# Reordered start-up loads and weight splits, with the first expert's load cut in two

A Trainium2 kernel in raw Bass, reviewed for correctness before it was run.

## The reference

~~~python
import numpy as np
import jax
import jax.numpy as jnp
def _softmax(x, axis=-1):
    return jax.nn.softmax(x, axis=axis)
def _gelu(x):
    return jax.nn.gelu(x, approximate=True)
def _silu(x):
    return jax.nn.silu(x)
def _sigmoid(x):
    return jax.nn.sigmoid(x)
def _layernorm(x, axis=-1, eps=1e-05):
    m = jnp.mean(x, axis=axis, keepdims=True)
    v = jnp.var(x, axis=axis, keepdims=True)
    return (x - m) / jnp.sqrt(v + eps)
def _scatter_add(tgt, idx, src, axis=0):
    return tgt.at[idx].add(src)
def _segment_sum(src, seg, n):
    return jax.ops.segment_sum(src, seg, n)
kernel_name = 'mk_cond_resid_d1_seqx_r2_4b7b71'
def setup_inputs(seed: int=0):
    np.random.seed(seed)
    _w = jnp.asarray
    def _rec_inputs():
        import jax
        import jax.numpy as jnp
        _rk = jax.random.key(seed)
        x = -0.000125 + 0.9999 * jax.random.normal(jax.random.fold_in(_rk, 1), (16, 512, 512), jnp.float32)
        _lenS = 512 - jax.random.randint(jax.random.fold_in(_rk, 7), (16,), 0, max(1, 512 // 4) + 1, jnp.int32)
        _lenS2 = 512 - jax.random.randint(jax.random.fold_in(_rk, 8), (16,), 0, max(1, 512 // 4) + 1, jnp.int32)
        itok_B_0_7 = jax.random.randint(jax.random.fold_in(_rk, 11), (16,), 0, 8, jnp.int32)
        return (x, itok_B_0_7)
    x, itok_B_0_7 = _rec_inputs()
    def _L0_cond_setup():
        import jax, jax.numpy as jnp
        import numpy as np
        IN, HID, OUT, PART, E = (512, 2048, 512, 128, 8)
        B, N = (16, 1024)
        key = jax.random.key(seed)
        ks = jax.random.split(key, 8)
        s1 = 1.0 / np.sqrt(IN)
        s2 = 1.0 / np.sqrt(HID)
        return {'x': jax.random.normal(ks[0], (B, N, IN), dtype=jnp.float32), 'indices': jax.random.randint(ks[1], (B,), 0, E, dtype=jnp.int64), 'W1': jax.random.uniform(ks[2], (IN, HID), jnp.float32, -s1, s1), 'b1': jax.random.uniform(ks[3], (HID,), jnp.float32, -s1, s1), 'W2': jax.random.uniform(ks[4], (HID, OUT - PART), jnp.float32, -s2, s2), 'b2': jax.random.uniform(ks[5], (OUT - PART,), jnp.float32, -s2, s2), 'We': jax.random.uniform(ks[6], (E, HID, PART), jnp.float32, -s2, s2), 'be': jax.random.uniform(ks[7], (E, PART), jnp.float32, -s2, s2)}
    _L0_cond_all = _L0_cond_setup()
    _L0_cond_in = {k: v for k, v in _L0_cond_all.items() if k in ('W1', 'b1', 'W2', 'b2', 'We', 'be')}
    del _L0_cond_all
    return {'x': x, 'itok_B_0_7': itok_B_0_7, 'L0_cond_W1': _L0_cond_in['W1'], 'L0_cond_b1': _L0_cond_in['b1'], 'L0_cond_W2': _L0_cond_in['W2'], 'L0_cond_b2': _L0_cond_in['b2'], 'L0_cond_We': _L0_cond_in['We'], 'L0_cond_be': _L0_cond_in['be']}
def reference(x, itok_B_0_7, L0_cond_W1, L0_cond_b1, L0_cond_W2, L0_cond_b2, L0_cond_We, L0_cond_be):
    import jax
    import jax.numpy as jnp
    def _L0_cond_ref(x, indices, W1, b1, W2, b2, We, be):
        import jax, jax.numpy as jnp
        import numpy as np
        IN, HID, OUT, PART, E = (512, 2048, 512, 128, 8)
        B, N = (16, 1024)
        h = jax.nn.gelu(jnp.einsum('bni,ih->bnh', x, W1) + b1, approximate=False)
        shared_x = jnp.einsum('bnh,ho->bno', h, W2) + b2
        We_sel = We[indices]
        be_sel = be[indices]
        expert_x = jnp.einsum('bnh,bhp->bnp', h, We_sel) + be_sel[:, None, :]
        return jnp.concatenate([shared_x, expert_x], axis=-1)
    x = x + _L0_cond_ref(x, itok_B_0_7, L0_cond_W1, L0_cond_b1, L0_cond_W2, L0_cond_b2, L0_cond_We, L0_cond_be)
    return x
_drawn_inputs = setup_inputs
def setup_inputs(seed=0):
    import zlib
    import numpy as np
    out = dict(_drawn_inputs(seed))
    spreads = {}
    factors = {'L0_cond_b1': 6.363, 'L0_cond_b2': 4.872, 'L0_cond_be': 8.0}
    for name, (base, spread) in spreads.items():
        noise = np.random.default_rng([zlib.crc32(name.encode()), seed]).standard_normal(out[name].shape)
        drawn = base * np.exp(spread * noise) if base else spread * noise
        out[name] = jnp.asarray(drawn.astype(out[name].dtype))
    for name, factor in factors.items():
        out[name] = (out[name] * factor).astype(out[name].dtype)
    return out
~~~

## The kernel before

This version passed the check below.

~~~python
from contextlib import ExitStack
import concourse.bass as bass
from concourse import mybir
P = 128
B, N, IN, HID, OUT = 16, 512, 512, 2048, 512
PART, E = 128, 8
SHARED = OUT - PART
KC = IN // P
HT = HID // P
OT = OUT // P
ST = SHARED // P
WCOLS = IN + SHARED
W_RING = 4
H_BANKS = 4
HF_RING = 2
H_RING = 3
LAG = 2
WARM = 10
EG = 4
GT = HT // EG
EARLY_W = W_RING + LAG + GT
F32 = mybir.dt.float32
F32R = mybir.dt.float32r
BF16 = mybir.dt.bfloat16
ALU = mybir.AluOpType
ACT = mybir.ActivationFunctionType
def build(nc, x, idx, w, we, b1, b2, be, out):
    with ExitStack() as ctx:
        def sb(name, shape, dt):
            return ctx.enter_context(nc.sbuf_tensor(name, shape, dt))
        def sem(name):
            return ctx.enter_context(nc.semaphore(name))
        w_hi = sb("w_hi", [P, HT, WCOLS], F32R)
        w_lo = sb("w_lo", [P, HT, WCOLS], F32R)
        e_hi = sb("e_hi", [P, EG, GT * PART], F32R)
        e_lo = sb("e_lo", [P, EG, GT * PART], F32R)
        w_raw = sb("w_raw", [P, W_RING, WCOLS], F32)
        e_raw = sb("e_raw", [P, EG, GT * PART], F32)
        x_raw = sb("x_raw", [P, 2, KC, N], F32)
        x_hi = sb("x_hi", [P, KC, N], F32R)
        x_lo = sb("x_lo", [P, KC, N], F32R)
        h_f32 = sb("h_f32", [P, HF_RING, N], F32)
        h_hi = sb("h_hi", [P, H_RING, N], F32R)
        h_lo = sb("h_lo", [P, H_RING, N], F32R)
        out_sb = sb("out_sb", [P, OT, N], F32)
        b1_sb = sb("b1_sb", [P, HT], F32)
        b2_sb = sb("b2_sb", [P, ST], F32)
        be_sb = sb("be_sb", [P, 2], F32)
        warm = sb("warm", [P, N], BF16)
        gelu_warm = sb("gelu_warm", [P, 1], F32)
        h_ps = ctx.enter_context(nc.psum_tensor("h_ps", [P, H_BANKS, N], F32))
        out_ps = ctx.enter_context(nc.psum_tensor("out_ps", [P, OT, N], F32))
        first_x_loaded = [sem(f"first_x_loaded{k}") for k in range(KC)]
        x_loaded = [sem("x_loaded_even"), sem("x_loaded_odd")]
        w_loaded = [sem(f"w_loaded{r}") for r in range(W_RING)]
        first_w2_loaded = sem("first_w2_loaded")
        e_loaded = sem("e_loaded")
        biases_loaded = sem("biases_loaded")
        out_stored = [sem(f"out_stored{o}") for o in range(OT)]
        warm_zeroed = sem("warm_zeroed")
        x_hi_done = sem("x_hi_done")
        x_lo_done = sem("x_lo_done")
        w_hi_done = sem("w_hi_done")
        w_lo_done = sem("w_lo_done")
        e_hi_done = sem("e_hi_done")
        e_lo_done = sem("e_lo_done")
        h_hi_done = sem("h_hi_done")
        h_lo_done = sem("h_lo_done")
        layer1_done = sem("layer1_done")
        layer2_done = sem("layer2_done")
        out_summed = sem("out_summed")
        out_ready = sem("out_ready")
        block = ctx.enter_context(nc.Block())
        def x_full(b, par):
            return 8 * b + 8 * par
        @block.sync
        def _(sp):
            def load_w(m):
                if m >= W_RING:
                    sp.wait_ge(w_lo_done, m - W_RING + 2)
                sp.dma_start(w_raw[:, m % W_RING, :], w[m]).then_inc(w_loaded[m % W_RING], 16)
            def load_x(b, par):
                sp.dma_start(x_raw[:, par], x[bass.ds(b, 1)].rearrange("a p k n -> (a p) k n")).then_inc(x_loaded[par], 16)
            def expert_of(b):
                return sp.value_load(idx[0:1, bass.ds(b, 1)], min_val=0, max_val=E - 1)
            def load_expert(e, par):
                sp.dma_start(e_raw[:, :, :],
                             we[bass.ds(e, 1)].rearrange("a p (g n) -> (a p) g n", g=EG)).then_inc(e_loaded, 16)
                sp.dma_start(be_sb[:, par:par + 1],
                             be[bass.ds(e, 1)].rearrange("a p n -> (a p) n")).then_inc(e_loaded, 16)
            def store(b):
                for o in range(OT):
                    sp.wait_ge(out_ready, OT * b + o + 1)
                    sp.dma_start(out[bass.ds(b, 1), o].rearrange("a p n -> (a p) n"),
                                 out_sb[:, o, :]).then_inc(out_stored[o], 16)
            sp.dma_start(x_raw[:, 0, 0], x[0, :, 0]).then_inc(first_x_loaded[0], 16)
            sp.dma_start(w_raw[:, 0, :IN], w[0, :, :IN]).then_inc(w_loaded[0], 16)
            for k in range(1, KC):
                sp.dma_start(x_raw[:, 0, k], x[0, :, k]).then_inc(first_x_loaded[k], 16)
            sp.dma_start(b1_sb[:, :], b1).then_inc(biases_loaded, 16)
            sp.dma_start(w_raw[:, 0, IN:], w[0, :, IN:]).then_inc(first_w2_loaded, 16)
            load_w(1)
            load_expert(expert_of(0), 0)
            for m in range(2, W_RING):
                load_w(m)
            sp.dma_start(b2_sb[:, :], b2).then_inc(biases_loaded, 16)
            for m in range(W_RING, EARLY_W):
                load_w(m)
            e = expert_of(1)
            sp.wait_ge(e_lo_done, EG)
            load_expert(e, 1)
            for m in range(EARLY_W, HT):
                load_w(m)
            load_x(1, 1)
            store(0)
            with sp.Fori(0, B // 2 - 1) as pair:
                for par in (1, 0):
                    b = 2 * pair + 2 - par
                    sp.wait_ge(out_ready, OT * b)
                    load_x(b + 1, 1 - par)
                    e = expert_of(b + 1)
                    sp.wait_ge(e_lo_done, EG * b + EG)
                    load_expert(e, 1 - par)
                    store(b)
            store(B - 1)
            for o in range(OT):
                sp.wait_ge(out_stored[o], 16 * B)
        @block.scalar
        def _(act):
            def x_split(b, par, k):
                if isinstance(b, int) and b == 0:
                    act.wait_ge(first_x_loaded[k], 16)
                elif k == 0:
                    act.wait_ge(x_loaded[par], x_full(b, par))
                    act.wait_ge(layer1_done, HT * b)
                nc.scalar.activation(x_hi[:, k], x_raw[:, par, k], ACT.Copy).then_inc(x_hi_done, 1)
            def w_split(m, c=slice(0, WCOLS)):
                if c.start:
                    act.wait_ge(first_w2_loaded, 16)
                else:
                    act.wait_ge(w_loaded[m % W_RING], 16 * (m // W_RING + 1))
                nc.scalar.activation(w_hi[:, m, c], w_raw[:, m % W_RING, c], ACT.Copy).then_inc(w_hi_done, 1)
            def e_split(b, g, first=False):
                act.wait_ge(e_loaded, 32 * b + 32)
                if not first:
                    if g < EG - 1:
                        act.wait_ge(layer2_done, (HT - 1) * (b - 1) + GT * (g + 1))
                    else:
                        act.wait_ge(out_summed, OT * b)
                nc.scalar.activation(e_hi[:, g], e_raw[:, g], ACT.Copy).then_inc(e_hi_done, 1)
            def gelu(b, m):
                act.wait_ge(layer1_done, HT * b + m + 1)
                if m >= HF_RING:
                    act.wait_ge(h_lo_done, HT * b + m - HF_RING + 1)
                if m >= H_RING:
                    act.wait_ge(layer2_done, (HT - 1) * b + m - H_RING + 1)
                bank, bias = h_ps[:, m % H_BANKS], b1_sb[:, m:m + 1]
                nc.scalar.activation(h_f32[:, m % HF_RING], bank, ACT.Gelu, bias=bias)
                nc.scalar.activation(h_hi[:, m % H_RING], bank, ACT.Gelu, bias=bias).then_inc(h_hi_done, 1)
            def batch(b, par, first=False, last=False):
                for m in range(HT):
                    gelu(b, m)
                    if first and m + LAG + 1 < HT:
                        w_split(m + LAG + 1)
                    if first and m in (1, 2):
                        e_split(b, m, first=True)
                    if m == 3:
                        e_split(b, EG - 1, first=first)
                    if m > 3 and m % GT == 3 and not last:
                        e_split(b + 1, m // GT - 1)
                if not last:
                    for k in range(KC):
                        x_split(b + 1, 1 - par, k)
            act.wait_ge(warm_zeroed, 1)
            nc.scalar.activation(gelu_warm[:, :], warm[:, 0:1], ACT.Gelu)
            x_split(0, 0, 0)
            w_split(0, slice(0, IN))
            for k in range(1, KC):
                x_split(0, 0, k)
            w_split(0, slice(IN, WCOLS))
            w_split(1)
            e_split(0, 0, first=True)
            w_split(2)
            act.wait_ge(biases_loaded, 32)
            batch(0, 0, first=True)
            with act.Fori(0, B // 2 - 1) as pair:
                batch(2 * pair + 1, 1)
                batch(2 * pair + 2, 0)
            batch(B - 1, 1, last=True)
        @block.vector
        def _(dve):
            def x_split(b, par, k):
                dve.wait_ge(x_hi_done, KC * b + k + 1)
                nc.vector.tensor_tensor(x_lo[:, k], x_raw[:, par, k], x_hi[:, k].bitcast(F32),
                                        ALU.subtract).then_inc(x_lo_done, 1)
            def w_split(m, c=slice(0, WCOLS)):
                dve.wait_ge(w_hi_done, 1 if c.stop == IN else m + 2)
                nc.vector.tensor_tensor(w_lo[:, m, c], w_raw[:, m % W_RING, c], w_hi[:, m, c].bitcast(F32),
                                        ALU.subtract).then_inc(w_lo_done, 1)
            def e_split(b, g):
                dve.wait_ge(e_hi_done, EG * b + g + 1)
                nc.vector.tensor_tensor(e_lo[:, g], e_raw[:, g], e_hi[:, g].bitcast(F32),
                                        ALU.subtract).then_inc(e_lo_done, 1)
            def h_split(b, m):
                dve.wait_ge(h_hi_done, HT * b + m + 1)
                nc.vector.tensor_tensor(h_lo[:, m % H_RING], h_f32[:, m % HF_RING],
                                        h_hi[:, m % H_RING].bitcast(F32), ALU.subtract).then_inc(h_lo_done, 1)
            def finish(b, par, first=False):
                for o in range(OT):
                    dve.wait_ge(out_summed, OT * b + o + 1)
                    if not first:
                        dve.wait_ge(out_stored[o], 16 * b)
                    bias = b2_sb[:, o:o + 1] if o < ST else be_sb[:, par:par + 1]
                    nc.vector.scalar_tensor_tensor(out_sb[:, o], out_ps[:, o], bias, x_raw[:, par, o],
                                                   ALU.add, ALU.add).then_inc(out_ready, 1)
            def batch(b, par, first=False, last=False):
                for m in range(HT):
                    h_split(b, m)
                    if first and m + LAG + 1 < HT:
                        w_split(m + LAG + 1)
                    if first and m in (1, 2):
                        e_split(b, m)
                    if m == 3:
                        e_split(b, EG - 1)
                    if m > 3 and m % GT == 3 and not last:
                        e_split(b + 1, m // GT - 1)
                if not last:
                    for k in range(KC):
                        x_split(b + 1, 1 - par, k)
                finish(b, par, first)
            nc.vector.memset(warm[:, :], 0.0).then_inc(warm_zeroed, 1)
            x_split(0, 0, 0)
            w_split(0, slice(0, IN))
            for k in range(1, KC):
                x_split(0, 0, k)
            w_split(0, slice(IN, WCOLS))
            w_split(1)
            e_split(0, 0)
            w_split(2)
            dve.wait_ge(biases_loaded, 32)
            batch(0, 0, first=True)
            with dve.Fori(0, B // 2 - 1) as pair:
                batch(2 * pair + 1, 1)
                batch(2 * pair + 2, 0)
            batch(B - 1, 1, last=True)
        @block.tensor
        def _(pe):
            def product(ps, hi, lo, v_hi, v_lo, start, stop):
                nc.tensor.matmul(ps, hi, v_hi, start=start, stop=False)
                nc.tensor.matmul(ps, hi, v_lo, start=False, stop=False)
                return nc.tensor.matmul(ps, lo, v_hi, start=False, stop=stop)
            def layer1(b, m, first):
                if first:
                    pe.wait_ge(w_lo_done, m + 2 if m else 1)
                if m >= H_BANKS:
                    pe.wait_ge(h_hi_done, HT * b + m - H_BANKS + 1)
                for k in range(KC):
                    if m == 0:
                        pe.wait_ge(x_lo_done, KC * b + k + 1)
                    c = slice(k * P, (k + 1) * P)
                    last = product(h_ps[:, m % H_BANKS], w_hi[:, m, c], w_lo[:, m, c],
                                   x_hi[:, k], x_lo[:, k], k == 0, k == KC - 1)
                last.then_inc(layer1_done, 1)
            def layer2(m, o):
                if o < ST:
                    hi, lo, c = w_hi[:, m], w_lo[:, m], slice(IN + o * P, IN + (o + 1) * P)
                else:
                    hi, lo, c = e_hi[:, m // GT], e_lo[:, m // GT], slice(m % GT * PART, (m % GT + 1) * PART)
                return product(out_ps[:, o], hi[:, c], lo[:, c], h_hi[:, m % H_RING], h_lo[:, m % H_RING],
                               m == 0, m == HT - 1)
            def layer2_inputs(b, m):
                pe.wait_ge(h_lo_done, HT * b + m + 1)
                if m % GT == 0:
                    pe.wait_ge(e_lo_done, EG * b + m // GT + 1)
            def batch(b, first=False):
                for m in range(HT):
                    layer1(b, m, first)
                    if m < LAG:
                        continue
                    layer2_inputs(b, m - LAG)
                    for o in range(OT):
                        if m == LAG and not first:
                            pe.wait_ge(out_ready, OT * (b - 1) + o + 1)
                        last = layer2(m - LAG, o)
                    last.then_inc(layer2_done, 1)
                layer2_inputs(b, HT - 2)
                for o in range(OT + LAG):
                    if o < OT:
                        last = layer2(HT - 2, o)
                        if o == OT - 1:
                            last.then_inc(layer2_done, 1)
                    if o == LAG:
                        layer2_inputs(b, HT - 1)
                    if o >= LAG:
                        layer2(HT - 1, o - LAG).then_inc(out_summed, 1)
            pe.wait_ge(warm_zeroed, 1)
            for _ in range(WARM):
                nc.tensor.matmul(h_ps[:, H_BANKS - 1], warm[:, :P], warm[:, :], start=True, stop=True)
            batch(0, first=True)
            with pe.Fori(1, B) as b:
                batch(b)
def kernel(x, itok_B_0_7, L0_cond_W1, L0_cond_b1, L0_cond_W2, L0_cond_b2, L0_cond_We, L0_cond_be):
    import numpy as np
    import concourse.bacc as bacc
    from concourse.bass_utils import run_bass_kernel_spmd
    def rows(a, n):
        return np.asarray(a).reshape(n, P, -1)
    w1 = rows(L0_cond_W1, KC).reshape(KC, P, HT, P).transpose(2, 1, 0, 3).reshape(HT, P, IN)
    w2 = rows(L0_cond_W2, HT)
    arrays = {
        "x": np.asarray(x).reshape(B, N, KC, P).transpose(0, 3, 2, 1),
        "idx": np.asarray(itok_B_0_7).reshape(1, B),
        "w": np.concatenate([w1, w2], axis=2),
        "we": np.asarray(L0_cond_We).reshape(E, HT, P, PART).transpose(0, 2, 1, 3).reshape(E, P, HID),
        "b1": np.asarray(L0_cond_b1).reshape(HT, P).T,
        "b2": np.asarray(L0_cond_b2).reshape(ST, P).T,
        "be": np.asarray(L0_cond_be).reshape(E, P, 1),
    }
    arrays = {f"{k}_dram": np.ascontiguousarray(a) for k, a in arrays.items()}
    nc = bacc.Bacc("TRN2", target_bir_lowering=False, num_devices=1)
    args = [nc.dram_tensor(k, a.shape, mybir.dt.from_np(a.dtype), kind="ExternalInput").ap()
            for k, a in arrays.items()]
    out = nc.dram_tensor("out_dram", (B, OT, P, N), F32, kind="ExternalOutput").ap()
    build(nc, *args, out)
    got = run_bass_kernel_spmd(nc, [arrays], core_ids=[0]).results[0]["out_dram"]
    return got.transpose(0, 3, 1, 2).reshape(B, N, OUT)
~~~

## The change

The change shortens the start of the kernel by bringing operands in the order in which the tensor engine needs them. Weight row 1 now loads and is split before the second-layer half of row 0. The first quarter of the first expert's weights gets its own DMA and semaphore, so its split need not wait for the whole expert. A helper, `w_count`, gives the semaphore value that marks each weight row as split in the new order.

~~~diff
--- before.py
+++ after.py
@@ -23,8 +23,12 @@
 F32R = mybir.dt.float32r
 BF16 = mybir.dt.bfloat16
 ALU = mybir.AluOpType
 ACT = mybir.ActivationFunctionType
+def w_count(m, c=slice(0, WCOLS)):
+    if m == 0:
+        return 1 if c.stop == IN else 3
+    return 2 if m == 1 else m + 2
 def build(nc, x, idx, w, we, b1, b2, be, out):
     with ExitStack() as ctx:
         def sb(name, shape, dt):
             return ctx.enter_context(nc.sbuf_tensor(name, shape, dt))
@@ -53,8 +57,9 @@
         first_x_loaded = [sem(f"first_x_loaded{k}") for k in range(KC)]
         x_loaded = [sem("x_loaded_even"), sem("x_loaded_odd")]
         w_loaded = [sem(f"w_loaded{r}") for r in range(W_RING)]
         first_w2_loaded = sem("first_w2_loaded")
+        first_e_loaded = sem("first_e_loaded")
         e_loaded = sem("e_loaded")
         biases_loaded = sem("biases_loaded")
         out_stored = [sem(f"out_stored{o}") for o in range(OT)]
         warm_zeroed = sem("warm_zeroed")
@@ -76,17 +81,17 @@
         @block.sync
         def _(sp):
             def load_w(m):
                 if m >= W_RING:
-                    sp.wait_ge(w_lo_done, m - W_RING + 2)
+                    sp.wait_ge(w_lo_done, w_count(m - W_RING))
                 sp.dma_start(w_raw[:, m % W_RING, :], w[m]).then_inc(w_loaded[m % W_RING], 16)
             def load_x(b, par):
                 sp.dma_start(x_raw[:, par], x[bass.ds(b, 1)].rearrange("a p k n -> (a p) k n")).then_inc(x_loaded[par], 16)
             def expert_of(b):
                 return sp.value_load(idx[0:1, bass.ds(b, 1)], min_val=0, max_val=E - 1)
-            def load_expert(e, par):
-                sp.dma_start(e_raw[:, :, :],
-                             we[bass.ds(e, 1)].rearrange("a p (g n) -> (a p) g n", g=EG)).then_inc(e_loaded, 16)
+            def load_expert(e, par, g0=0):
+                groups = we[bass.ds(e, 1)].rearrange("a p (g n) -> (a p) g n", g=EG)
+                sp.dma_start(e_raw[:, g0:], groups[:, g0:]).then_inc(e_loaded, 16)
                 sp.dma_start(be_sb[:, par:par + 1],
                              be[bass.ds(e, 1)].rearrange("a p n -> (a p) n")).then_inc(e_loaded, 16)
             def store(b):
                 for o in range(OT):
@@ -97,12 +102,17 @@
             sp.dma_start(w_raw[:, 0, :IN], w[0, :, :IN]).then_inc(w_loaded[0], 16)
             for k in range(1, KC):
                 sp.dma_start(x_raw[:, 0, k], x[0, :, k]).then_inc(first_x_loaded[k], 16)
             sp.dma_start(b1_sb[:, :], b1).then_inc(biases_loaded, 16)
+            load_w(1)
             sp.dma_start(w_raw[:, 0, IN:], w[0, :, IN:]).then_inc(first_w2_loaded, 16)
-            load_w(1)
-            load_expert(expert_of(0), 0)
-            for m in range(2, W_RING):
+            load_w(2)
+            e = expert_of(0)
+            sp.dma_start(e_raw[:, 0], we[bass.ds(e, 1), :, :GT * PART].rearrange("a p n -> (a p) n")
+                         ).then_inc(first_e_loaded, 16)
+            load_w(3)
+            load_expert(e, 0, 1)
+            for m in range(4, W_RING):
                 load_w(m)
             sp.dma_start(b2_sb[:, :], b2).then_inc(biases_loaded, 16)
             for m in range(W_RING, EARLY_W):
                 load_w(m)
@@ -140,9 +150,12 @@
                 else:
                     act.wait_ge(w_loaded[m % W_RING], 16 * (m // W_RING + 1))
                 nc.scalar.activation(w_hi[:, m, c], w_raw[:, m % W_RING, c], ACT.Copy).then_inc(w_hi_done, 1)
             def e_split(b, g, first=False):
-                act.wait_ge(e_loaded, 32 * b + 32)
+                if first and g == 0:
+                    act.wait_ge(first_e_loaded, 16)
+                else:
+                    act.wait_ge(e_loaded, 32 * b + 32)
                 if not first:
                     if g < EG - 1:
                         act.wait_ge(layer2_done, (HT - 1) * (b - 1) + GT * (g + 1))
                     else:
@@ -176,12 +189,12 @@
             x_split(0, 0, 0)
             w_split(0, slice(0, IN))
             for k in range(1, KC):
                 x_split(0, 0, k)
+            w_split(1)
             w_split(0, slice(IN, WCOLS))
-            w_split(1)
+            w_split(2)
             e_split(0, 0, first=True)
-            w_split(2)
             act.wait_ge(biases_loaded, 32)
             batch(0, 0, first=True)
             with act.Fori(0, B // 2 - 1) as pair:
                 batch(2 * pair + 1, 1)
@@ -193,9 +206,9 @@
                 dve.wait_ge(x_hi_done, KC * b + k + 1)
                 nc.vector.tensor_tensor(x_lo[:, k], x_raw[:, par, k], x_hi[:, k].bitcast(F32),
                                         ALU.subtract).then_inc(x_lo_done, 1)
             def w_split(m, c=slice(0, WCOLS)):
-                dve.wait_ge(w_hi_done, 1 if c.stop == IN else m + 2)
+                dve.wait_ge(w_hi_done, w_count(m, c))
                 nc.vector.tensor_tensor(w_lo[:, m, c], w_raw[:, m % W_RING, c], w_hi[:, m, c].bitcast(F32),
                                         ALU.subtract).then_inc(w_lo_done, 1)
             def e_split(b, g):
                 dve.wait_ge(e_hi_done, EG * b + g + 1)
@@ -232,12 +245,12 @@
             x_split(0, 0, 0)
             w_split(0, slice(0, IN))
             for k in range(1, KC):
                 x_split(0, 0, k)
+            w_split(1)
             w_split(0, slice(IN, WCOLS))
-            w_split(1)
+            w_split(2)
             e_split(0, 0)
-            w_split(2)
             dve.wait_ge(biases_loaded, 32)
             batch(0, 0, first=True)
             with dve.Fori(0, B // 2 - 1) as pair:
                 batch(2 * pair + 1, 1)
@@ -250,9 +263,9 @@
                 nc.tensor.matmul(ps, hi, v_lo, start=False, stop=False)
                 return nc.tensor.matmul(ps, lo, v_hi, start=False, stop=stop)
             def layer1(b, m, first):
                 if first:
-                    pe.wait_ge(w_lo_done, m + 2 if m else 1)
+                    pe.wait_ge(w_lo_done, w_count(m, slice(0, IN)) if m == 0 else w_count(m))
                 if m >= H_BANKS:
                     pe.wait_ge(h_hi_done, HT * b + m - H_BANKS + 1)
                 for k in range(KC):
                     if m == 0:
~~~

## The check

The check is the build for the chip, then a run in the instruction-level simulator with its race detector on. The run must end, and the outputs must be finite and agree with the reference within bounds. The ways it can end:

A. it passes
B. a data race: two accesses to the same memory (SBUF, PSUM or DRAM) that nothing orders, a PSUM bank conflict among them
C. a semaphore race: a wait that different increments can meet, or an increment or clear that is not ordered with a wait and can change what the wait sees
D. deadlock or hang: instructions wait on each other for ever, whether the build finds the cycle, the simulator stops, or the run times out
E. NaN or inf turns up in an output or on the way
F. wrong values: finite, but they differ from the reference by more than the check allows
G. a read of memory that was never written or still holds another tile's data, or an access out of bounds
H. the build refuses the kernel: no space, an operand or instruction that the hardware rules do not allow, or a check of the builder such as low-precision accumulation
I. the chip stops the program with an error

## The review, before the run

**Split counters (most at risk).** `w_hi_done` and `w_lo_done` are positional counters, so swapping two splits changes what each value means. The order on scalar and vector is now row 0 `:IN` (1), row 1 (2), row 0 `IN:` (3), row 2 (4), row 3 (5, at `m == 0` of the first batch), then `m + 2`. `w_count` returns 1 or 3 for row 0, 2 for row 1 and `m + 2` otherwise, which matches. Both engines changed their prologue in the same way, and each counter has one engine incrementing it in order.

**Waits on those counters.**
- Vector: `dve.wait_ge(w_hi_done, w_count(m, c))` gives 1, 2, 3, 4, 5 in program order. For `slice(IN, WCOLS)`, `c.stop` is 896, so the result is 3.
- Tensor, layer 1: row 0 waits for 1, row 1 for 2, row 2 for 4. `layer2(0, o)` reads `w_hi[:, 0, IN:]` with no weight wait of its own. It first runs at `m == LAG`, after `layer1(b, 2, first)` waited for 4, which covers 3.
- Sync: `load_w(4)` reuses slot 0 and waits for `w_count(0)`. The default slice makes that 3, so both halves have been read. `load_w(5)` waits for 2, `load_w(6)` for 4 and `load_w(7)` for 5. Vector's split follows scalar's read through `w_hi_done`, so both readers are covered.

**DMA semaphores for weights.** Row 0 `:IN` puts 16 on `w_loaded[0]` and `load_w(4)` makes it 32. Scalar's split of row 4 waits for `16 * (4 // 4 + 1)` = 32. The other half of row 0 uses `first_w2_loaded`, so moving `load_w(1)` ahead of it shares nothing.

**Expert buffer.** Group 0 arrives on `first_e_loaded`, which gets one 16 and is waited for at 16. Groups 1–3 and the bias put 32 on `e_loaded`. `e_split(0, 1..3)` waits for `32 * b + 32` = 32, so both DMAs must finish. The DMA page of the Trainium skill says partial counts on a shared semaphore prove nothing; here every wait asks for the full sum.

Batch 0 still adds 32 to `e_loaded`, so batch `b` still waits for `32 * (b + 1)`. The next full load of `e_raw` follows `sp.wait_ge(e_lo_done, EG)`. That count of 4 includes group 0's split, and hence the `first_e_loaded` transfer. The DMA into `e_raw[:, 1:]` may run while scalar reads `e_raw[:, 0]`, but the bytes are disjoint: 2 KiB, then 6 KiB per partition.

**Expert bias.** `be_sb` column 0 is still covered by `e_loaded` at 32. Vector's `finish` follows it through scalar's `e_split(0, 1)` and `e_hi_done`.

**Shapes.** `we` is `[8, 128, 2048]`; `:GT * PART` takes 512 columns, and `a p n -> (a p) n` gives `[128, 512]`, matching `e_raw[:, 0]`. `groups[:, 1:]` and `e_raw[:, 1:]` are both `[128, 3, 512]`. In later calls `g0 = 0` restores the full transfer. `range(4, W_RING)` is empty, so rows 1, 2 and 3 load once each, and row 4 starts in the ring loop.

**Deadlock.** Sync reaches the `b2` load without any semaphore wait, so `biases_loaded` gets its 32. Rows 4–9 load before sync waits for `e_lo_done` 4. The split of group 3 sits at `m == 3`, after the split of row 6, which is already queued. The first split needing row 10 is at `m == 7`, so the cycle stays open.

**Unchanged and sound.** The PSUM split is four banks for `h_ps` and four for `out_ps`, one accumulation group per bank at a time. The x buffers, stores, h ring and numerics are untouched, and no SBUF tensor grew. One more semaphore makes 31 named ones.

**Least trusted.** `groups[:, g0:]` slices an access pattern that already carries a register offset, which the earlier version never did in two steps. It only adds a constant 512-element offset, and the index stays inside the eight experts, so no rule shown refuses it.

Chances: A 94%, B 1.5%, C 1%, D 1%, E 0.2%, F 0.5%, G 0.5%, H 1.2%, I 0.1%.

Forecast: A

## The result

The version passed the check.

## Which parts matter

Each of these was run through the same check:

- the change without its part at lines 86 to 104 (from `def load_expert(e, par):`) of the kernel before: deadlocked ("DeadlockException: Deadlock detected! / simulate(): machine quiescent with 7 timeline(s) still parked — deadlock: /   core 0 I-1310: parked on SemWait { wait: SyncWait { sync_type: semaphore, id: 126, ant_name: Some("h_lo_done"), wait_mode: sem_ge_imm, wait_value: Some(1), wait_reg: None }, receive_overhead_ns: 12 }")
- the change without its part at lines 144 to 144 (from `act.wait_ge(e_loaded, 32 * b + 32)`) of the kernel before: passed the check

## Why

The change renumbers two positional counters and adds one semaphore.

**Row 0's second half.** Scalar and vector now split row 0 `:IN`, row 1, row 0 `IN:`, row 2. `dve.wait_ge(w_hi_done, w_count(m, c))` therefore needs 1, 2, 3, 4, and `w_count` returns these. The old expression gives 3 for row 1 and `m + 2` = 2 for the second half of row 0. Taken alone, that 2 is too small, since row 1's split already brings the counter to 2. But vector runs row 1's split first, and its old wait for 3 would already cover scalar's write of `w_hi[:, 0, IN:]`, so the old expression would hold row 1 back rather than open a race here. Not run.

**Ring slot 0.** `sp.wait_ge(w_lo_done, w_count(m - W_RING))` makes `load_w(4)` wait for 3, when both halves of row 0 have been read. The old `m - W_RING + 2` gives 2, which row 1's split meets. The DMA could then overwrite `w_raw[:, 0, IN:]` before its split. Not run. For row 5 the new value is 2, which is row 1's place.

**Tensor engine.** `layer2(0, o)` has no weight wait of its own. It follows `layer1(0, 2, first)`, which waits for `w_count(2)` = 4, and 4 lies past the 3 that row 0's second half needs.

**The first expert's semaphore.** `first_e_loaded` has one increment of 16, on the DMA into `e_raw[:, 0]`, and one wait, `act.wait_ge(first_e_loaded, 16)`. The run without the part at lines 86 to 104 restores the old load, which brings in all four groups but signals only `e_loaded`.

In code order, scalar's `e_split(0, 0, first=True)` stands before `batch(0, 0, first=True)`. Vector's `e_split(0, 0)` likewise stands before its batch, whose first step is `h_split(0, 0)`. On the tensor engine, `layer2_inputs(b, m - LAG)` first runs after three `layer1` calls.

Scalar waits for an increment that no engine issues. Vector waits for scalar's `e_hi_done`, and the tensor engine waits for vector's `h_lo_done`. The message prints the last of these: `h_lo_done` with `wait_value: Some(1)`. The data was loaded; only its signal was missing. The chain ends in a missing increment, not a cycle.

**The wait itself.** The run without the part at line 144 makes group 0's split wait for `e_loaded` at 32, which groups 1–3 and the bias supply. No engine then waits on `first_e_loaded`, and the check still passed. So the check does not need that wait. In the code it is the one wait on the semaphore of group 0's own DMA, and it lets group 0's split start without waiting for the later DMAs. Why the detector accepts the variant is not shown. Both transfers are issued by sync, group 0's first, which fits.

**What later loads need.** Sync reaches `load_expert(e, 1)` only after `sp.wait_ge(e_lo_done, EG)`. The four splits of batch 0 supply that 4, group 0's among them, so `e_raw` is not overwritten early.

**Not settled.** No run takes out `w_count` or the swapped splits. What the old values would do rests on the arithmetic above. No timing is shown, so the gain at the start is unmeasured.

## On a chip

The DMA page of the Trainium skill says that completion is not first-in-first-out per issuing engine and that only the full count on a DMA's semaphore shows that its data has landed. The version as written waits for full counts on the new loads, while the variant without line 144 would rest on order between two DMAs. Nothing shown measures the shorter start-up on a chip.

## The review in hindsight

The forecast of A was right. The deciding step was renumbering the counters from the actual program order: "1, 2, 3, 4, 5 in program order", then checking `load_w(4)` against 3 instead of assuming `m + 2`. At `load_w(4)` the old formula would have been too small; on vector its 2 for row 0's second half would have been covered by its 3 for row 1, which runs first.

The review also matched `first_e_loaded` correctly, "one 16 and is waited for at 16". The run without the new loads shows that the wait needs its increment: the wait alone deadlocks.

The line-144 run does not count against that step: the check accepts group 0's split behind `e_loaded` alone, but the removed wait is the only one on the semaphore of group 0's own DMA.

The place it trusted least, `groups[:, g0:]`, built and ran without trouble. The bigger hazard lay in the renumbered counters, which it rightly listed first, so the two rankings do not agree.

## What to carry to other kernels

When work guarded by a counting semaphore is reordered, number the increments again in program order and test every wait on every engine against the new numbers, ring reuse included. When a load is split onto a new semaphore, keep the increment and the wait together: the wait without the increment deadlocked here, and the tool named a wait two engines away from the missing signal. A pass with a wait removed shows that the check did not need it, not that the order holds on a chip: wait for the full count on the DMA's own semaphore.
